# Transformer block: normalised rotary causal attention, then a routed sixteen-expert MoE

A Trainium2 kernel in raw Bass, and a series of changes to it. Each change is traced through the code, then its result is given.

The kernel normalises 1024 rows of width 256, runs causal attention in eight groups of two heads with rotary embedding, and then a sixteen-expert layer with top-4 routing. Most fp32 matmul operands (not those of `scores`) are split into a high part, copied by the scalar engine (the router weights' by the vector engine), and a low part, subtracted by Pool or the vector engine; `product` sums three of the four cross terms in PSUM. Five instruction streams run side by side: `sp` issues the DMAs, `pool` computes low parts and powers, `sc` copies and activates, `dve` does statistics, softmax and sums, and `pe` multiplies and transposes. The eight PSUM banks are shared under several names, such as `ps_v`, `ps_gu`, `ps_dn` and `XT_BANKS`. Counting semaphores alone order the streams: each producer adds one (a DMA 16), and most waits are for a count computed from group, pair, expert or norm index.

## The inputs

The reference program's inputs, by name, type and shape:

~~~text
L0_attn_x: float32 [4, 256, 256]
L0_attn_wq: float32 [256, 16, 128]
L0_attn_wk: float32 [256, 16, 128]
L0_attn_wv: float32 [256, 16, 128]
L0_attn_wo: float32 [16, 128, 256]
L0_ffn_router_weight: float32 [16, 256]
L0_ffn_router_bias: float32 [16]
L0_ffn_gate_up_proj: float32 [16, 256, 512]
L0_ffn_gate_up_proj_bias: float32 [16, 512]
L0_ffn_down_proj: float32 [16, 256, 256]
L0_ffn_down_proj_bias: float32 [16, 256]
~~~

## The kernel

This version passes the check below. Parts that the changes do not touch are left out, as marked.

~~~python
from contextlib import ExitStack
import numpy as np
import concourse.bass as bass
from concourse import mybir
F32 = mybir.dt.float32
F32R = mybir.dt.float32r
ALU = mybir.AluOpType
ACT = mybir.ActivationFunctionType
AX_X = mybir.AxisListType.X
P = 128
B, T, M = 4, 256, 256
H, D = 16, 128
E, DF, TOP = 16, 256, 4
N = B * T
KM = M // P
TILES = N // P
HALF = N // 2
GROUPS = H // 2
PAIRS = 2 * B
QK_CHUNKS = 8
LEAD = 4
EPS = 1e-5
NEG = -1e30
ALPHA, LIMIT = 1.702, 7.0
SENTINEL = -3.0e38
FILL = 3.0e38
def pair_head(p):
    return (p // 2) % 2
def pair_batch(p):
    return 2 * (p // 4) + p % 2
def block_kernel(nc, x_d, wq_d, wk_d, wv_d, wo_d, rw_d, rb_d, gu_d, gub_d, dn_d, dnb_d,
                 rope_cos_d, rope_sin_d, mask_d, ident_d, out_d):
    ctx = ExitStack()
    with ctx:
        def sb(name, shape, dt=F32):
            return ctx.enter_context(nc.sbuf_tensor(name, shape, dt))
        def sem(name):
            return ctx.enter_context(nc.semaphore(name))
# ... lines 39 to 65 left out
        V = sb("V", [P, B, 2, 2 * D])
# ... lines 67 to 108 left out
        bank = [ctx.enter_context(nc.psum_tensor(f"bank{i}", [P, 512], F32)) for i in range(8)]
        ps_qk = bank[0:2]
        ps_s, ps_pT, ps_oT, ps_v = bank[2:6]
        ps_r = bank[6:8]
        ps_gu = [bank[0:2], bank[2:4]]
        ps_dn = [bank[4:6], bank[6:8]]
        XT_BANKS = [bank[i] for i in (2, 3, 4, 6, 0, 1, 4, 5)]
        dma_x = [sem(f"dma_x{u}") for u in range(4)]
        dma_ident = sem("dma_ident")
        dma_rope = sem("dma_rope")
        dma_mask = sem("dma_mask")
        dma_small = sem("dma_small")
        dma_qk = [sem(f"dma_qk{a}") for a in range(2)]
        dma_v = sem("dma_v")
        dma_o = [sem(f"dma_o{a}") for a in range(2)]
        dma_gu = sem("dma_gu")
        dma_dn = sem("dma_dn")
        dma_out = sem("dma_out")
        pool_const = sem("pool_const")
        pool_rstd = sem("pool_rstd")
        pool_shift = sem("pool_shift")
        pool_sin = sem("pool_sin")
        pool_qk = [sem(f"pool_qk{a}") for a in range(2)]
        pool_v = sem("pool_v")
        pool_o = [sem(f"pool_o{a}") for a in range(2)]
        pool_gu = [sem(f"pool_gu{r}") for r in range(2)]
        pool_dn = sem("pool_dn")
        pool_act = sem("pool_act")
        act_norm = sem("act_norm")
        act_x = sem("act_x")
        act_moe = sem("act_moe")
        act_xT = sem("act_xT")
        act_logits = sem("act_logits")
        act_swap = sem("act_swap")
        act_exp = sem("act_exp")
        act_pT = sem("act_pT")
        act_v = sem("act_v")
# ... lines 146 to 164 left out
        dve_small = sem("dve_small")
        dve_route = sem("dve_route")
        dve_routeT = sem("dve_routeT")
        dve_gate = sem("dve_gate")
        dve_up = sem("dve_up")
        dve_act = sem("dve_act")
        dve_moe = sem("dve_moe")
        dve_out = sem("dve_out")
        pe_xT = sem("pe_xT")
        pe_qk = sem("pe_qk")
        pe_s = sem("pe_s")
        pe_pT = sem("pe_pT")
        pe_oT = sem("pe_oT")
# ... lines 178 to 185 left out
        pe_dn = sem("pe_dn")
        def halves_first(e):
            return isinstance(e, int) and e in (0, E - 1)
        def step_rc(e, q):
            return (q % 2, q // 2) if halves_first(e) else (q // 2, q % 2)
        NORMS = ([("x", u) for u in range(4)] + [("a", 0), ("a", 1), ("b", 0), ("b", 1), ("a", 2), ("a", 3), ("b", 2), ("b", 3)]
                 + [("moe", u) for u in range(4)])
        APPLIED = [n for n in NORMS if n[0] != "a"]
        V_CHUNK = {2: (0, 2), 3: (0, 3), 6: (1, 0), 7: (1, 1)}
# ... lines 195 to 203 left out
        def _(sp):
            def load_x(u):
                sp.dma_start(x[:, 2 * u:2 * u + 2, :], x_rows[:, 2 * u:2 * u + 2, :]).then_inc(dma_x[u], 16)
            def load_qk(a, g):
                sp.dma_start(raw_qk[a][:, 0, :, :], wq_cols[2 * g + a]).then_inc(dma_qk[a], 16)
                sp.dma_start(raw_qk[a][:, 1, :, :], wk_cols[2 * g + a]).then_inc(dma_qk[a], 16)
            def load_v(g):
                sp.dma_start(raw_v[:, :, :], wv_cols[g]).then_inc(dma_v, 16)
            def load_o(a, g):
                sp.dma_start(raw_o[a][:, :], wo_d[2 * g + a]).then_inc(dma_o[a], 16)
            load_x(0)
            load_x(1)
            load_qk(0, 0)
            sp.dma_start(ident[:, :], ident_d).then_inc(dma_ident, 16)
            load_x(2)
            sp.dma_start(rope_cos[:, :], rope_cos_d).then_inc(dma_rope, 16)
            sp.dma_start(rope_sin[:, :], rope_sin_d).then_inc(dma_rope, 16)
            load_qk(1, 0)
            load_x(3)
            load_v(0)
            sp.dma_start(mask[:, :], mask_d).then_inc(dma_mask, 16)
            load_o(0, 0)
            load_o(1, 0)
            sp.dma_start(rw[:, :], rw_d).then_inc(dma_small, 16)
            sp.dma_start(rb[:, :], rb_d.rearrange("(e o) -> e o", o=1)).then_inc(dma_small, 16)
            sp.dma_start(gub_rows[:, :], gub_d.rearrange("e (r c) -> (e r) c", r=2)).then_inc(dma_small, 16)
            sp.dma_start(dnb[:, :], dnb_d).then_inc(dma_small, 16)
            with sp.Fori(1, GROUPS) as g:
                sp.wait_ge(pool_qk[0], g)
                load_qk(0, g)
                sp.wait_ge(pool_qk[1], g)
                load_qk(1, g)
                sp.wait_ge(pool_v, g)
                load_v(g)
                sp.wait_ge(pool_o[0], g)
                load_o(0, g)
                sp.wait_ge(pool_o[1], g)
                load_o(1, g)
            sp.dma_start(raw_gu[:, :, :], gu_rows[0]).then_inc(dma_gu, 16)
            sp.dma_start(raw_dn[:, :, :], dn_rows[0]).then_inc(dma_dn, 16)
            with sp.Fori(1, E) as e:
                sp.wait_ge(pool_gu[0], e)
                sp.wait_ge(pool_gu[1], e)
                sp.dma_start(raw_gu[:, :, :], gu_rows[e]).then_inc(dma_gu, 16)
                sp.wait_ge(pool_dn, e)
                sp.dma_start(raw_dn[:, :, :], dn_rows[e]).then_inc(dma_dn, 16)
            for u in range(4):
                sp.wait_ge(dve_out, u + 1)
                sp.dma_start(out_rows[:, 2 * u:2 * u + 2, :], xn[:, 2 * u:2 * u + 2, :]).then_inc(dma_out, 16)
            sp.wait_ge(dma_out, 16 * 4)
        @block.gpsimd
        def _(pool):
            pool.memset(minus_half[:, :], -0.5).then_inc(pool_const, 1)
            pool.memset(attn[:, :, :], 0.0).then_inc(pool_const, 1)
            pool.memset(logits[:, :, E:E + 8], SENTINEL).then_inc(pool_const, 1)
            pool.wait_ge(pool_const, 1)
            def power(kind, u):
                n = NORMS.index((kind, u))
                cols = slice(2 * n, 2 * n + 2)
                pool.wait_ge(dve_var, n + 1)
                pool.tensor_tensor(rstd[:, cols], var_eps[:, cols], minus_half[:, :], ALU.pow).then_inc(pool_rstd, 1)
                pool.wait_ge(pool_rstd, n + 1)
                pool.tensor_tensor(shift[:, cols], minus_mean[:, cols], rstd[:, cols], ALU.mult).then_inc(pool_shift, 1)
            def low(out, raw, high, ready, n, done):
                pool.wait_ge(ready, n)
                pool.tensor_tensor(out, raw, high.bitcast(F32), ALU.subtract).then_inc(done, 1)
            def low_qk(a, g):
                low(qk_l[a][:, :, :, :], raw_qk[a][:, :, :, :], qk_h[a][:, :, :, :], act_qk[a], g + 1, pool_qk[a])
            def low_v(g):
                low(wv_l[:, :, :], raw_v[:, :, :], wv_h[:, :, :], act_wv, g + 1, pool_v)
            def low_o(a, g):
                low(wo_l[a][:, :], raw_o[a][:, :], wo_h[a][:, :], act_wo[a], g + 1, pool_o[a])
            def times_sine(n, w):
                pool.wait_ge(act_swap, n + 1)
                v = by_sin[:, w, :].rearrange("p (b t) -> p b t", b=2)
                pool.tensor_tensor(v, v, rope_sin[:, :].unsqueeze(1).broadcast_to([P, 2, T]), ALU.mult).then_inc(pool_sin, 1)
            def slot(g, p, last):
                if not (last and p >= QK_CHUNKS - LEAD):
                    times_sine(QK_CHUNKS * g + p + LEAD, p % 2)
                if p == 1:
                    low_o(1, g)
                if not last:
                    if p == 2:
                        low_qk(0, g + 1)
                    if p == 4:
                        low_qk(1, g + 1)
                    if p == 5:
                        low_v(g + 1)
                    if p == 7:
                        low_o(0, g + 1)
            power("x", 0)
            power("x", 1)
            low_qk(0, 0)
            power("x", 2)
            low_qk(1, 0)
            power("x", 3)
            pool.wait_ge(dma_rope, 32)
            for n in range(LEAD):
                times_sine(n, n % 2)
                if n == 1:
                    low_v(0)
            low_o(0, 0)
            with pool.Fori(0, GROUPS - 1) as g:
                for p in range(PAIRS):
                    slot(g, p, False)
            for p in range(PAIRS):
                slot(GROUPS - 1, p, True)
            def gu_view(r):
                return raw_gu[:, :, :].rearrange("p k (d s) -> p k s d", s=2)[:, :, :, r * P:(r + 1) * P]
            def low_gu(r, e):
                low(gu_l[r][:, :, :, :], gu_view(r), gu_h[r][:, :, :, :], act_gu[r], e + 1, pool_gu[r])
            def low_dn(e):
                low(dn_l[:, :, :], raw_dn[:, :, :], dn_h[:, :, :], act_dn, e + 1, pool_dn)
            low_gu(0, 0)
            for kind, u in NORMS[4:12]:
                power(kind, u)
                if (kind, u) == ("a", 0):
                    low_gu(1, 0)
                if (kind, u) == ("a", 1):
                    low_dn(0)
            def low_act(e, q):
                r, c = step_rc(e, q)
                pool.wait_ge(act_act, 4 * e + q + 1)
                pool.tensor_tensor(actT_l[:, r, c * HALF:(c + 1) * HALF], act[:, q % 2, :],
                                   actT_h[:, r, c * HALF:(c + 1) * HALF].bitcast(F32),
                                   ALU.subtract).then_inc(pool_act, 1)
            def expert(e):
                low_gu(1, e)
# ... lines 332 to 342 left out
                expert(e)
            low_gu(1, E - 1)
            low_act(E - 1, 0)
            low_act(E - 1, 1)
            low_dn(E - 1)
            low_act(E - 1, 2)
            low_act(E - 1, 3)
            for u in range(4):
                power("moe", u)
        @block.scalar
        def _(sc):
            def copy(out, in_):
                return sc.activation(out, in_, ACT.Copy)
            def high_qk(a, g, free=True):
                sc.wait_ge(dma_qk[a], 32 * g + 32)
                if free:
                    sc.wait_ge(pe_qk, QK_CHUNKS * g - 2 + 2 * a)
                copy(qk_h[a][:, :, :, :], raw_qk[a][:, :, :, :]).then_inc(act_qk[a], 1)
            def high_v(g, free=True):
                sc.wait_ge(dma_v, 16 * g + 16)
                if free:
                    sc.wait_ge(pe_v, 4 * g)
                copy(wv_h[:, :, :], raw_v[:, :, :]).then_inc(act_wv, 1)
            def high_o(a, g, free=True):
                sc.wait_ge(dma_o[a], 16 * g + 16)
                if free:
                    sc.wait_ge(pe_r, PAIRS * g - (0 if a else 2))
                copy(wo_h[a][:, :], raw_o[a][:, :]).then_inc(act_wo[a], 1)
            def swap(n, w):
                sc.wait_ge(dve_cos, n + 1)
                sc.wait_ge(dve_rope, n - 1) if not (isinstance(n, int) and n < 2) else None
                copy(by_sin[0:64, w, :], ps_qk[w][64:128, :])
                copy(by_sin[64:128, w, :], ps_qk[w][0:64, :]).then_inc(act_swap, 1)
            def softmax_exp(g, p):
                k = PAIRS * g + p
                sc.wait_ge(dve_max, k + 1)
                if not (isinstance(k, int) and k < 2):
                    sc.wait_ge(pe_pT, k - 1)
                for i, (lo, hi) in enumerate([(0, P), (P, P + T)]):
                    e = sc.activation(prob[:, p % 2, lo:hi], score[:, p % 2, lo:hi], ACT.Exp,
                                      bias=row_bias[:, p % 2, i:i + 1], scale=-1.0,
                                      accum_out=row_sum[:, p % 2, i:i + 1])
                e.then_inc(act_exp, 1)
            def values(m, b, free):
                sc.wait_ge(pe_v, m + 1)
                if free is not None:
                    sc.wait_ge(pe_oT, free)
                copy(V[:, b, :, :], ps_v[:, :].rearrange("p (s c) -> p s c", s=2)).then_inc(act_v, 1)
# ... lines 391 to 396 left out
            def probT_out(g, p):
                sc.wait_ge(pe_pT, PAIRS * g + p + 1)
                copy(probT[:, :], ps_pT[:, 0:P + T]).then_inc(act_pT, 1)
            def slot(g, p, first, last):
                if not (first and p == 0):
                    oT_high(g - (p == 0), (p - 1) % PAIRS)
                if not (last and p == PAIRS - 1):
                    softmax_exp(g + (p == PAIRS - 1), (p + 1) % PAIRS)
                probT_out(g, p)
                if not (last and p >= QK_CHUNKS - LEAD):
                    swap(QK_CHUNKS * g + p + LEAD, p % 2)
                if p in V_CHUNK and not (last and V_CHUNK[p][0]):
                    dg, b = V_CHUNK[p]
                    free = None if first and not dg else PAIRS * (g + dg - 1) + 4 * (b // 2) + 2 + b % 2 + 1
                    values(4 * (g + dg) + b, b, free)
                if p == 1:
                    high_o(1, g, not first)
                if not last:
                    if p == 2:
                        high_qk(0, g + 1)
                    if p == 4:
                        high_qk(1, g + 1)
                    if p == 5:
                        high_v(g + 1)
                    if p == 7:
                        high_o(0, g + 1)
            def normalise(kind, u, out, src, each_tile=None):
                n = NORMS.index((kind, u))
                sc.wait_ge(pool_shift, n + 1)
                for i in range(2):
                    m = sc.activation(out[:, 2 * u + i, :], src[:, 2 * u + i, :], ACT.Identity,
                                      bias=shift[:, 2 * n + i:2 * n + i + 1], scale=rstd[:, 2 * n + i:2 * n + i + 1])
                    if each_tile is not None:
                        m.then_inc(each_tile, 1)
                if each_tile is None:
                    m.then_inc(act_norm, 1)
            def shift_x(u):
                n = NORMS.index(("a", u))
                sc.wait_ge(pool_shift, n + 1)
                for i in range(2):
                    m = sc.activation(x[:, 2 * u + i, :], x[:, 2 * u + i, :], ACT.Identity, bias=shift[:, 2 * n + i:2 * n + i + 1])
                m.then_inc(act_x, 1)
            def xT_high(n, bank_of):
                sc.wait_ge(pe_xT, n + 1)
                c = (n % 4) * T
                copy(xT_h[:, :, c:c + T], bank_of[:, :].rearrange("p (k t) -> p k t", k=KM)).then_inc(act_xT, 1)
            normalise("x", 0, xn, x)
            high_qk(0, 0, False)
            normalise("x", 1, xn, x)
            xT_high(0, XT_BANKS[0])
            xT_high(1, XT_BANKS[1])
            high_qk(1, 0, False)
            normalise("x", 2, xn, x)
            swap(0, 0)
            normalise("x", 3, xn, x)
            swap(1, 1)
            high_v(0, False)
            xT_high(2, XT_BANKS[2])
            swap(2, 0)
            xT_high(3, XT_BANKS[3])
            swap(3, 1)
            high_o(0, 0, False)
            values(0, 0, None)
            softmax_exp(0, 0)
            values(1, 1, None)
            for p in range(PAIRS):
                slot(0, p, True, False)
            with sc.Fori(1, GROUPS - 1) as g:
                for p in range(PAIRS):
                    slot(g, p, False, False)
            def gu_view(r):
                return raw_gu[:, :, :].rearrange("p k (d s) -> p k s d", s=2)[:, :, :, r * P:(r + 1) * P]
            def high_gu(r, e, free=True):
                sc.wait_ge(dma_gu, 16 * e + 16)
                if free:
                    sc.wait_ge(pe_gu, 3 if isinstance(e, int) and e == 1 and r == 0 else 4 * e - 2 + 2 * r)
                for k in range(KM):
                    c = copy(gu_h[r][:, k, :, :], gu_view(r)[:, k, :, :])
                c.then_inc(act_gu[r], 1)
            def high_dn(e, free=True):
                sc.wait_ge(dma_dn, 16 * e + 16)
                if free:
                    sc.wait_ge(pe_dn, 4 * e)
                copy(dn_h[:, :, :], raw_dn[:, :, :]).then_inc(act_dn, 1)
            for p in range(4):
                slot(GROUPS - 1, p, False, True)
            for p in range(4, PAIRS):
                oT_high(GROUPS - 1, p - 1)
                if p == 4:
                    softmax_exp(GROUPS - 1, p + 1)
                probT_out(GROUPS - 1, p)
                if p + 2 < PAIRS:
                    softmax_exp(GROUPS - 1, p + 2)
                if p in (4, 6):
                    high_gu((p - 4) // 2, 0, False)
                if p == 7:
                    high_dn(0, False)
            oT_high(GROUPS - 1, PAIRS - 1)
            def gelu(e, q, first):
                s = 4 * e + q
                sc.wait_ge(dve_gate, s + 1)
                if not (first and q < 2):
                    sc.wait_ge(dve_act, s - 1)
                sc.activation(glu[:, q % 2, :], gate[:, q % 2, :], ACT.Gelu_apprx_sigmoid).then_inc(act_glu, 1)
            def act_high(e, q, first):
                s = 4 * e + q
                r, c = step_rc(e, q)
                sc.wait_ge(dve_act, s + 1)
                if not first:
                    sc.wait_ge(pe_dn, 4 * (e - 1) + 2 * c + 2)
                copy(actT_h[:, r, c * HALF:(c + 1) * HALF], act[:, q % 2, :]).then_inc(act_act, 1)
            def expert(e):
                high_gu(1, e)
# ... lines 510 to 513 left out
                gelu(e, 2, False)
                act_high(e, 1, False)
                high_dn(e)
                act_high(e, 2, False)
                gelu(e, 3, False)
                act_high(e, 3, False)
            normalise("b", 0, xn, x)
            xT_high(4, XT_BANKS[4])
            normalise("b", 1, xn, x)
            xT_high(5, XT_BANKS[5])
            normalise("b", 2, xn, x)
            normalise("b", 3, xn, x)
            xT_high(6, XT_BANKS[6])
            xT_high(7, XT_BANKS[7])
            gelu(0, 0, True)
            act_high(0, 0, True)
# ... lines 530 to 536 left out
            gelu(0, 2, True)
            sc.wait_ge(dve_small, 8)
            sc.activation(expo[:, :, :], shifted[:, :, :], ACT.Exp).then_inc(act_small, 1)
            act_high(0, 2, True)
# ... lines 541 to 544 left out
            high_gu(1, E - 1)
            for q in range(4):
                gelu(E - 1, q, False)
                act_high(E - 1, q, False)
                if q == 1:
                    high_dn(E - 1)
                shift_x(q)
            for u in range(4):
                normalise("moe", u, moe, moe, act_moe)
        @block.vector
        def _(dve):
            steps = [0]
            def chain(ins):
                steps[0] += 1
                ins.then_inc(dve_stat, 1)
                dve.wait_ge(dve_stat, steps[0])
            def row_stats(src, kind, u):
                n = NORMS.index((kind, u))
                tiles = slice(2 * u, 2 * u + 2)
# ... lines 564 to 570 left out
                dve.tensor_scalar(minus_mean[:, cols], mean_var[:, tiles, 0], -1.0, None, ALU.mult)
                dve.tensor_scalar(var_eps[:, cols], mean_var[:, tiles, 1], EPS, None, ALU.add).then_inc(dve_var, 1)
            def xT_low(n):
                dve.wait_ge(act_xT, n + 1)
                c = (n % 4) * T
                dve.tensor_tensor(xT_l[:, :, c:c + T], XT_BANKS[n][:, :].rearrange("p (k t) -> p k t", k=KM),
                                  xT_h[:, :, c:c + T].bitcast(F32), ALU.subtract).then_inc(dve_xT, 1)
            for u in range(4):
                dve.wait_ge(dma_x[u], 16)
# ... lines 580 to 583 left out
            def cosine(n, w):
                dve.wait_ge(pe_qk, n + 1)
                if not (isinstance(n, int) and n < 2):
                    dve.wait_ge(dve_rope, n - 1)
# ... lines 588 to 590 left out
            def rotate(n, w, j, free):
                dve.wait_ge(pool_sin, n + 1)
                dve.wait_ge(dve_cos, n + 1)
                if free is not None:
                    dve.wait_ge(pe_s, free)
                dve.tensor_tensor(qkT[:, w, j, :], by_cos[:, w, :], by_sin[:, w, :], ALU.add).then_inc(dve_rope, 1)
            def await_scores(g, p):
                k = PAIRS * g + p
                dve.wait_ge(pe_s, k + 1)
                if not (isinstance(k, int) and k < 2):
                    dve.wait_ge(act_exp, k - 1)
                dve.memset(row_sum[:, p % 2, :], 0.0)
            def row_max(p):
                for i, (lo, hi) in enumerate([(0, P), (P, P + T)]):
                    m = dve.tensor_tensor_reduce(score[:, p % 2, lo:hi], ps_s[:, lo:hi], mask[:, P:T] if i == 0 else mask[:, :],
                                                 -1.0 / D, FILL, ALU.add, ALU.min, row_bias[:, p % 2, i:i + 1])
                m.then_inc(dve_max, 1)
# ... lines 608 to 616 left out
            def oT_low(g, p):
                dve.wait_ge(act_oT, PAIRS * g + p + 1)
                dve.tensor_tensor(oT_l[:, p % 2, :], ps_oT[:, 0:T], oT_h[:, p % 2, :].bitcast(F32),
                                  ALU.subtract).then_inc(dve_oT, 1)
            def add_attn(g, p):
                dve.wait_ge(pe_r, PAIRS * g + p + 1)
                b = pair_batch(p)
                v = attn[:, 2 * b:2 * b + 2, :]
                dve.tensor_tensor(v, ps_r[b % 2][:, :].rearrange("p (s m) -> p s m", s=2), v, ALU.add).then_inc(dve_attn, 1)
            def slot(g, p, first, last):
                if not (last and p == PAIRS - 1):
                    await_scores(g + (p == PAIRS - 1), (p + 1) % PAIRS)
                    row_max((p + 1) % PAIRS)
                if not (first and p == 0):
                    oT_low(g - (p == 0), (p - 1) % PAIRS)
                if not (last and p > QK_CHUNKS - LEAD):
                    n, unit = QK_CHUNKS * g + p + LEAD - 1, (p + LEAD - 1) // 2
                    free = None if first and unit < 4 else PAIRS * g + 2 * unit - 6
                    rotate(n, (p + 1) % 2, unit % 4, free)
                if not (last and p >= QK_CHUNKS - LEAD):
                    cosine(QK_CHUNKS * g + p + LEAD, p % 2)
                if not (last and p == PAIRS - 1):
                    normalise_prob(g + (p == PAIRS - 1), (p + 1) % PAIRS)
                if not (first and p < 2) and pair_head((p - 2) % PAIRS):
                    add_attn(g - (p < 2), (p - 2) % PAIRS)
            dve.wait_ge(dma_rope, 32)
            for n in range(LEAD):
                cosine(n, n % 2)
                if n >= 1:
                    rotate(n - 1, (n - 1) % 2, (n - 1) // 2, None)
            xT_low(2)
            xT_low(3)
            await_scores(0, 0)
            dve.wait_ge(dma_mask, 16)
            row_max(0)
            normalise_prob(0, 0)
            dve.wait_ge(pool_const, 3)
            for p in range(PAIRS):
# ... lines 655 to 658 left out
            def attn_stats(u):
                dve.wait_ge(dve_attn, 4 * (GROUPS - 1) + u + 1)
                row_stats(attn, "a", u)
            def residual(u):
                n = NORMS.index(("a", u))
                dve.wait_ge(pool_rstd, n + 1)
                for i in range(2):
                    m = dve.scalar_tensor_tensor(out=x[:, 2 * u + i, :], in0=attn[:, 2 * u + i, :],
                                                 scalar=rstd[:, 2 * n + i:2 * n + i + 1], in1=x[:, 2 * u + i, :],
                                                 op0=ALU.mult, op1=ALU.add)
                chain(m)
                row_stats(x, "b", u)
            def small_tables():
                dve.wait_ge(pe_small, 1)
                dve.tensor_copy(gate_bias[:, :], ps_v[:, 0:2 * E])
                dve.tensor_scalar(up_bias[:, :], ps_v[:, 2 * E:4 * E], 1.0, None, ALU.add)
                dve.tensor_copy(rwT_h[:, :, :], ps_v[:, 4 * E:6 * E].rearrange("p (k e) -> p k e", k=KM)).then_inc(dve_small, 1)
                dve.wait_ge(dve_small, 1)
                dve.tensor_tensor(rwT_l[:, :, :], ps_v[:, 4 * E:6 * E].rearrange("p (k e) -> p k e", k=KM),
                                  rwT_h[:, :, :].bitcast(F32), ALU.subtract).then_inc(dve_small, 1)
            for p in range(4):
                slot(GROUPS - 1, p, False, True)
            for p in range(4, PAIRS):
                ahead = p + (1 if p == 4 else 2)
                if ahead < PAIRS:
                    await_scores(GROUPS - 1, ahead)
                    row_max(ahead)
                if p == 5:
                    small_tables()
                oT_low(GROUPS - 1, p - 1)
                if p == 4:
                    rotate(QK_CHUNKS * GROUPS - 1, 1, 3, PAIRS * GROUPS - 8)
                if p + 1 < PAIRS:
                    normalise_prob(GROUPS - 1, p + 1)
                if p == 4:
                    await_scores(GROUPS - 1, p + 2)
                    row_max(p + 2)
                if p < 6:
                    add_attn(GROUPS - 1, p - 2)
                if p in (5, 6):
                    attn_stats(p - 5)
            residual(0)
            oT_low(GROUPS - 1, PAIRS - 1)
            residual(1)
            add_attn(GROUPS - 1, PAIRS - 2)
            attn_stats(2)
            xT_low(4)
            add_attn(GROUPS - 1, PAIRS - 1)
            attn_stats(3)
            xT_low(5)
            residual(2)
            residual(3)
            def router():
                dve.wait_ge(pe_logits, 1)
                dve.tensor_copy(logits[:, :, 0:E], bank[6][:, 0:TILES * E].rearrange("p (t e) -> p t e", e=E)).then_inc(dve_small, 1)
                dve.wait_ge(dve_small, 3)
                for t in range(TILES):
                    m = dve.max(best[:, t, :], logits[:, t, 0:E])
                m.then_inc(dve_small, 1)
                dve.wait_ge(dve_small, 4)
                dve.memset(best[:, :, TOP:8], SENTINEL).then_inc(dve_small, 1)
                dve.wait_ge(dve_small, 5)
                for t in range(TILES):
                    m = dve.match_replace(marked[:, t, :], best[:, t, :], logits[:, t, :], FILL)
                m.then_inc(dve_small, 1)
                dve.wait_ge(dve_small, 6)
                dve.tensor_tensor(chosen[:, :, :], marked[:, :, 0:E], logits[:, :, 0:E], ALU.not_equal).then_inc(dve_small, 1)
                dve.tensor_tensor(shifted[:, :, :], logits[:, :, 0:E], best[:, :, 0:1].broadcast_to([P, TILES, E]),
                                  ALU.subtract).then_inc(dve_small, 1)
                dve.wait_ge(act_small, 1)
                dve.wait_ge(dve_small, 8)
                dve.tensor_tensor(weight[:, :, :], expo[:, :, :], chosen[:, :, :], ALU.mult).then_inc(dve_small, 1)
                dve.wait_ge(dve_small, 9)
                dve.tensor_reduce(wsum[:, :], weight[:, :, :], AX_X, ALU.add).then_inc(dve_small, 1)
                dve.wait_ge(dve_small, 10)
                dve.reciprocal(wrec[:, :], wsum[:, :]).then_inc(dve_small, 1)
                dve.wait_ge(dve_small, 11)
                dve.tensor_tensor(route[:, :, :], weight[:, :, :], wrec[:, :].unsqueeze(2).broadcast_to([P, TILES, E]),
                                  ALU.mult).then_inc(dve_route, 1)
            def turned_route():
                for c in range(2):
                    dve.wait_ge(pe_routeT, c + 1)
                    dve.tensor_copy(routeT[:, c * HALF:(c + 1) * HALF], bank[4 + c][0:E, :]).then_inc(dve_routeT, 1)
            def start_moe():
                for u in range(4):
                    dve.wait_ge(pe_dnb, u + 1)
                    dve.tensor_copy(moe[:, 2 * u:2 * u + 2, :], bank[4 + u][:, :].rearrange("p (s m) -> p s m", s=2)).then_inc(dve_moe, 1)
                dve.wait_ge(dve_moe, 4)
            def add_moe(e, c, batches=(0, 1)):
                for w in batches:
                    dve.wait_ge(pe_dn, 4 * e + 2 * c + w + 1)
                    if not (isinstance(e, int) and e == 0):
                        dve.wait_ge(dve_moe, 4 * e + 2 * c + w + 1)
                    for s in range(2):
                        t = 4 * c + 2 * w + s
                        m = dve.scalar_tensor_tensor(out=moe[:, t, :], in0=ps_dn[c][w][:, s * M:(s + 1) * M],
                                                     scalar=route[:, t, bass.ds(e, 1)], in1=moe[:, t, :],
                                                     op0=ALU.mult, op1=ALU.add)
                    m.then_inc(dve_moe, 1)
# ... lines 758 to 769 left out
            def gated(e, q, first):
# ... lines 771 to 773 left out
                if not (first and q < 2):
                    dve.wait_ge(pool_act, s - 1)
                dve.scalar_tensor_tensor(out=act[:, q % 2, :], in0=up[:, q % 2, :], scalar=1.0 + LIMIT,
                                         in1=glu[:, q % 2, :], op0=ALU.min, op1=ALU.mult).then_inc(dve_act, 1)
# ... lines 778 to 807 left out
                expert(e)
            for q in range(4):
                clamp(E - 1, q, False)
                gated(E - 1, q, False)
                if q < 2:
                    add_moe(E - 2, q)
            def finish(u):
                dve.wait_ge(act_x, u + 1)
                for t in (2 * u, 2 * u + 1):
                    dve.wait_ge(act_moe, t + 1)
                    m = dve.tensor_tensor(xn[:, t, :], moe[:, t, :], x[:, t, :], ALU.add)
                m.then_inc(dve_out, 1)
            for u in range(4):
                add_moe(E - 1, u // 2, [u % 2])
                dve.wait_ge(dve_moe, 4 * E + u + 1)
                row_stats(moe, "moe", u)
                if u >= 1:
                    finish(u - 1)
            finish(3)
        @block.tensor
        def _(pe):
            def product(out, pairs, first=True, last=True):
                terms = [t for lh, ll, rh, rl in pairs for t in ((lh, rh), (lh, rl), (ll, rh))]
                for i, (lhs, rhs) in enumerate(terms):
                    m = pe.matmul(out, lhs, rhs, start=first and i == 0, stop=last and i == len(terms) - 1,
                                  skip_group_check=not (first and last))
                return m
            def turn_rows(kind, u, n):
                pe.wait_ge(act_norm, APPLIED.index((kind, u)) + 1)
                for s in range(2):
                    for k in range(KM):
                        m = pe.transpose(XT_BANKS[n][:, k * T + s * P:k * T + (s + 1) * P],
                                         xn[:, 2 * u + s, k * P:(k + 1) * P], ident[:, :])
                m.then_inc(pe_xT, 1)
            def qk_chunk(n, w, a, c, group, free):
                pe.wait_ge(pool_qk[a], group + 1)
                if free:
                    pe.wait_ge(act_swap, n - 1)
                cols = slice(c * HALF, (c + 1) * HALF)
                product(ps_qk[w][:, :], [(qk_h[a][:, w, k, :], qk_l[a][:, w, k, :], xT_h[:, k, cols], xT_l[:, k, cols])
                                         for k in range(KM)]).then_inc(pe_qk, 1)
            def v_chunk(m, b, group, free):
                pe.wait_ge(pool_v, group + 1)
                if free:
                    pe.wait_ge(act_v, m)
                for s in range(2):
                    cols = slice((2 * b + s) * P, (2 * b + s + 1) * P)
                    v = product(ps_v[:, s * T:(s + 1) * T], [(xT_h[:, k, cols], xT_l[:, k, cols], wv_h[:, k, :], wv_l[:, k, :])
                                                             for k in range(KM)])
                v.then_inc(pe_v, 1)
            def scores(g, p, free):
                j, o = p // 2, (p % 2) * T
                if p % 2 == 0:
                    pe.wait_ge(dve_rope, QK_CHUNKS * g + 2 * j + 2)
                if free:
                    pe.wait_ge(dve_max, PAIRS * g + p)
                pe.matmul(ps_s[:, 0:P], qkT[:, 0, j, o:o + P], qkT[:, 1, j, o:o + P], start=True, stop=True)
                pe.matmul(ps_s[:, P:P + T], qkT[:, 0, j, o + P:o + T], qkT[:, 1, j, o:o + T],
                          start=True, stop=True).then_inc(pe_s, 1)
            def turn_prob(g, p, free):
                pe.wait_ge(dve_norm, PAIRS * g + p + 1)
                if free:
                    pe.wait_ge(act_pT, PAIRS * g + p)
                for i in range(3):
                    m = pe.transpose(ps_pT[:, i * P:(i + 1) * P], prob[:, p % 2, i * P:(i + 1) * P], ident[:, :])
                m.then_inc(pe_pT, 1)
# ... lines 874 to 892 left out
                                first=(a == 0 and s == 0), last=(a == 1))
                m.then_inc(pe_r, 1)
            def slot(g, p, first, last):
                if not (last and p >= QK_CHUNKS - LEAD):
                    unit = (p + LEAD) // 2
                    qk_chunk(QK_CHUNKS * g + p + LEAD, p % 2, unit % 2, (unit // 2) % 2, g + (unit >= 4), True)
                early = last and p > QK_CHUNKS - LEAD
                if early and p < PAIRS - 2:
                    scores(g, p + 2, True)
                turn_prob(g, p, not (first and p == 0))
                if not (first and p == 0):
                    output_rows(g - (p == 0), (p - 1) % PAIRS, first and p != 0)
                if not early:
                    scores(g + (p >= PAIRS - 2), (p + 2) % PAIRS, True)
                if p in V_CHUNK and not (last and V_CHUNK[p][0]):
                    dg, b = V_CHUNK[p]
                    v_chunk(4 * (g + dg) + b, b, g + dg, True)
                weigh_values(g, p, not (first and p == 0))
            pe.wait_ge(dma_ident, 16)
            turn_rows("x", 0, 0)
            turn_rows("x", 1, 1)
            pe.wait_ge(dve_xT, 2)
            qk_chunk(0, 0, 0, 0, 0, False)
            qk_chunk(1, 1, 0, 0, 0, False)
            turn_rows("x", 2, 2)
            qk_chunk(2, 0, 1, 0, 0, True)
            turn_rows("x", 3, 3)
            qk_chunk(3, 1, 1, 0, 0, True)
            v_chunk(0, 0, 0, False)
            scores(0, 0, False)
            v_chunk(1, 1, 0, True)
            pe.wait_ge(dve_xT, 4)
            scores(0, 1, True)
            for p in range(PAIRS):
                slot(0, p, True, False)
            with pe.Fori(1, GROUPS - 1) as g:
                for p in range(PAIRS):
                    slot(g, p, False, False)
            for p in range(PAIRS):
                slot(GROUPS - 1, p, False, True)
                if p == 4:
                    pe.wait_ge(act_v, 4 * GROUPS)
                    pe.wait_ge(dma_small, 64)
                    for s in range(2):
# ... lines 937 to 941 left out
            output_rows(GROUPS - 1, PAIRS - 1, False)
            def gate_up(e, q, free):
                r, c = step_rc(e, q)
                pe.wait_ge(pool_gu[r], e + 1)
                if free:
                    pe.wait_ge(dve_up, 4 * e + q - 1)
                cols = slice(c * HALF, (c + 1) * HALF)
                for w in range(2):
                    m = product(ps_gu[q % 2][w][:, :],
                                [(gu_h[r][:, k, w, :], gu_l[r][:, k, w, :], xT_h[:, k, cols], xT_l[:, k, cols])
                                 for k in range(KM)])
                m.then_inc(pe_gu, 1)
            def down(e, c):
                if c == 0:
                    pe.wait_ge(pool_dn, e + 1)
                if halves_first(e):
                    pe.wait_ge(pool_act, 4 * e + 2 * c + 2)
                else:
                    pe.wait_ge(pool_act, 4 * e + c + 3)
                for w in range(2):
                    pe.wait_ge(dve_moe, 4 * e + 2 * c + w + 1)
                    for s in range(2):
                        t = 4 * c + 2 * w + s
                        cols = slice(t * P, (t + 1) * P)
                        m = product(ps_dn[c][w][:, s * M:(s + 1) * M],
                                    [(actT_h[:, r, cols], actT_l[:, r, cols], dn_h[:, r, :], dn_l[:, r, :]) for r in range(2)])
                    m.then_inc(pe_dn, 1)
            def expert(e):
                for q in range(4):
                    gate_up(e, q, True)
                    if q in (1, 2):
                        down(e - 1, q - 1)
            turn_rows("b", 0, 4)
            turn_rows("b", 1, 5)
            pe.wait_ge(dve_xT, 6)
            gate_up(0, 0, False)
            pe.wait_ge(dve_small, 2)
            turn_rows("b", 2, 6)
            turn_rows("b", 3, 7)
            gate_up(0, 1, False)
            pe.wait_ge(dve_xT, 8)
            for c in range(2):
                cols = slice(c * HALF, (c + 1) * HALF)
                product(bank[6 + c][0:E, :], [(rwT_h[:, k, :], rwT_l[:, k, :], xT_h[:, k, cols], xT_l[:, k, cols])
                                              for k in range(KM)]).then_inc(pe_logitsT, 1)
            gate_up(0, 2, True)
            pe.wait_ge(act_logits, 2)
# ... lines 989 to 1017 left out
_INS = ["L0_attn_x", "L0_attn_wq", "L0_attn_wk", "L0_attn_wv", "L0_attn_wo", "L0_ffn_router_weight", "L0_ffn_router_bias",
# ... lines 1019 to 1032 left out
def kernel(**inputs):
# ... lines 1034 to 1038 left out
    for name, a in {**given, **_tables()}.items():
        arrays[f"in_{name}_dram"] = a
        args.append(nc.dram_tensor(f"in_{name}_dram", a.shape, mybir.dt.from_np(a.dtype), kind="ExternalInput").ap())
    args.append(nc.dram_tensor("out_0_dram", (B, T, M), F32, kind="ExternalOutput").ap())
# ... lines 1043 to 1046 left out
~~~

## The check

Each version is built for the chip and then run in the instruction-level simulator with its race detector on. The run must end, and the outputs must be finite and agree with the reference within bounds. A version can fail by a data race (a PSUM bank conflict among them), a semaphore race, a deadlock, NaN or inf, wrong values, a read of memory that it has not written, or a refusal by the build. The simulator fills memory that was never written with NaN and refuses most reads of bytes that still belong to an earlier tile.

## Change 1, to the kernel above

~~~diff
--- before.py
+++ after.py
@@ -136,7 +136,6 @@
         pool_act = sem("pool_act")
         act_norm = sem("act_norm")
         act_x = sem("act_x")
-        act_moe = sem("act_moe")
         act_xT = sem("act_xT")
         act_logits = sem("act_logits")
         act_swap = sem("act_swap")
@@ -168,6 +167,7 @@
         dve_gate = sem("dve_gate")
         dve_up = sem("dve_up")
         dve_act = sem("dve_act")
+        dve_low = sem("dve_low")
         dve_moe = sem("dve_moe")
         dve_out = sem("dve_out")
         pe_xT = sem("pe_xT")
@@ -346,7 +346,6 @@
             low_act(E - 1, 1)
             low_dn(E - 1)
             low_act(E - 1, 2)
-            low_act(E - 1, 3)
             for u in range(4):
                 power("moe", u)
         @block.scalar
@@ -420,16 +419,13 @@
                         high_v(g + 1)
                     if p == 7:
                         high_o(0, g + 1)
-            def normalise(kind, u, out, src, each_tile=None):
+            def normalise(kind, u, out, src):
                 n = NORMS.index((kind, u))
                 sc.wait_ge(pool_shift, n + 1)
                 for i in range(2):
                     m = sc.activation(out[:, 2 * u + i, :], src[:, 2 * u + i, :], ACT.Identity,
                                       bias=shift[:, 2 * n + i:2 * n + i + 1], scale=rstd[:, 2 * n + i:2 * n + i + 1])
-                    if each_tile is not None:
-                        m.then_inc(each_tile, 1)
-                if each_tile is None:
-                    m.then_inc(act_norm, 1)
+                m.then_inc(act_norm, 1)
             def shift_x(u):
                 n = NORMS.index(("a", u))
                 sc.wait_ge(pool_shift, n + 1)
@@ -550,7 +546,7 @@
                     high_dn(E - 1)
                 shift_x(q)
             for u in range(4):
-                normalise("moe", u, moe, moe, act_moe)
+                normalise("moe", u, moe, moe)
         @block.vector
         def _(dve):
             steps = [0]
@@ -683,8 +679,6 @@
                 if ahead < PAIRS:
                     await_scores(GROUPS - 1, ahead)
                     row_max(ahead)
-                if p == 5:
-                    small_tables()
                 oT_low(GROUPS - 1, p - 1)
                 if p == 4:
                     rotate(QK_CHUNKS * GROUPS - 1, 1, 3, PAIRS * GROUPS - 8)
@@ -700,6 +694,7 @@
             residual(0)
             oT_low(GROUPS - 1, PAIRS - 1)
             residual(1)
+            small_tables()
             add_attn(GROUPS - 1, PAIRS - 2)
             attn_stats(2)
             xT_low(4)
@@ -811,12 +806,14 @@
                 gated(E - 1, q, False)
                 if q < 2:
                     add_moe(E - 2, q)
+            dve.wait_ge(act_act, 4 * E)
+            dve.tensor_tensor(actT_l[:, 1, HALF:N], act[:, 1, :], actT_h[:, 1, HALF:N].bitcast(F32),
+                              ALU.subtract).then_inc(dve_low, 1)
             def finish(u):
+                dve.wait_ge(act_norm, APPLIED.index(("moe", u)) + 1)
                 dve.wait_ge(act_x, u + 1)
-                for t in (2 * u, 2 * u + 1):
-                    dve.wait_ge(act_moe, t + 1)
-                    m = dve.tensor_tensor(xn[:, t, :], moe[:, t, :], x[:, t, :], ALU.add)
-                m.then_inc(dve_out, 1)
+                tiles = slice(2 * u, 2 * u + 2)
+                dve.tensor_tensor(xn[:, tiles, :], moe[:, tiles, :], x[:, tiles, :], ALU.add).then_inc(dve_out, 1)
             for u in range(4):
                 add_moe(E - 1, u // 2, [u % 2])
                 dve.wait_ge(dve_moe, 4 * E + u + 1)
@@ -954,7 +951,10 @@
             def down(e, c):
                 if c == 0:
                     pe.wait_ge(pool_dn, e + 1)
-                if halves_first(e):
+                if c and halves_first(e) and e:
+                    pe.wait_ge(pool_act, 4 * e + 3)
+                    pe.wait_ge(dve_low, 1)
+                elif halves_first(e):
                     pe.wait_ge(pool_act, 4 * e + 2 * c + 2)
                 else:
                     pe.wait_ge(pool_act, 4 * e + c + 3)
~~~

The change moves the last `low_act` to the vector engine under `dve_low`, makes `finish` work on tile pairs after `act_norm` instead of `act_moe`, and runs `small_tables` after `residual(1)`. Two things are to be checked: whether `down(E - 1, 1)` waits for every quarter of `actT_l` it reads, and whether `small_tables` reads `ps_v` before that bank is written again.

`down(E - 1, 1)` reads rows r = 0 and r = 1 of `actT_l` in columns 512 to 1023, which `step_rc(E - 1, q)` assigns to q = 2 and q = 3. Four counts for each of fifteen earlier experts put `pool_act` at 60, and the three `low_act` calls left for `E - 1` make 61, 62 and 63. `pe.wait_ge(pool_act, 4 * e + 3)` asks for 63, which covers q = 2. For q = 3 the vector engine waits for `act_act` 64, from `act_high(E - 1, 3)`, and then raises `dve_low` to the awaited 1. That `act_high` had waited for `pe_dn` 60, so expert 14 has finished reading the quarter. `down(0, 1)` has e = 0 and keeps its wait for 4.

`small_tables` raises `dve_small` to 2 with its last read of `ps_v`, `bank[5]`. The next writer is `turn_rows("b", 3, 7)`, because `XT_BANKS[7]` is `bank[5]`, and `pe.wait_ge(dve_small, 2)` stands before it. The vector steps up to `residual(1)` await nothing issued behind that wait.

In `finish`, `act_norm` 9 + u follows four "x", four "b" and u + 1 "moe" calls.

Verdict: it passes the check.

Result: the version passed the check.

## Change 2, on top of change 1

~~~diff
--- before.py
+++ after.py
@@ -315,10 +315,9 @@
             def low_dn(e):
                 low(dn_l[:, :, :], raw_dn[:, :, :], dn_h[:, :, :], act_dn, e + 1, pool_dn)
             low_gu(0, 0)
+            low_gu(1, 0)
             for kind, u in NORMS[4:12]:
                 power(kind, u)
-                if (kind, u) == ("a", 0):
-                    low_gu(1, 0)
                 if (kind, u) == ("a", 1):
                     low_dn(0)
             def low_act(e, q):
@@ -483,10 +482,10 @@
                 probT_out(GROUPS - 1, p)
                 if p + 2 < PAIRS:
                     softmax_exp(GROUPS - 1, p + 2)
-                if p in (4, 6):
-                    high_gu((p - 4) // 2, 0, False)
-                if p == 7:
-                    high_dn(0, False)
+                if p in (4, 5):
+                    high_gu(p - 4, 0, False)
+                if p in (6, 7):
+                    normalise("a", p - 6, attn, attn)
             oT_high(GROUPS - 1, PAIRS - 1)
             def gelu(e, q, first):
                 s = 4 * e + q
@@ -513,9 +512,12 @@
                 act_high(e, 2, False)
                 gelu(e, 3, False)
                 act_high(e, 3, False)
+            high_dn(0, False)
             normalise("b", 0, xn, x)
+            normalise("a", 2, attn, attn)
             xT_high(4, XT_BANKS[4])
             normalise("b", 1, xn, x)
+            normalise("a", 3, attn, attn)
             xT_high(5, XT_BANKS[5])
             normalise("b", 2, xn, x)
             normalise("b", 3, xn, x)
@@ -675,20 +677,19 @@
             for p in range(4):
                 slot(GROUPS - 1, p, False, True)
             for p in range(4, PAIRS):
-                ahead = p + (1 if p == 4 else 2)
-                if ahead < PAIRS:
-                    await_scores(GROUPS - 1, ahead)
-                    row_max(ahead)
+                if p == 4:
+                    await_scores(GROUPS - 1, p + 1)
+                    row_max(p + 1)
                 oT_low(GROUPS - 1, p - 1)
                 if p == 4:
                     rotate(QK_CHUNKS * GROUPS - 1, 1, 3, PAIRS * GROUPS - 8)
+                if p < 6:
+                    add_attn(GROUPS - 1, p - 2)
                 if p + 1 < PAIRS:
                     normalise_prob(GROUPS - 1, p + 1)
-                if p == 4:
+                if p + 2 < PAIRS:
                     await_scores(GROUPS - 1, p + 2)
                     row_max(p + 2)
-                if p < 6:
-                    add_attn(GROUPS - 1, p - 2)
                 if p in (5, 6):
                     attn_stats(p - 5)
             residual(0)
@@ -697,9 +698,9 @@
             small_tables()
             add_attn(GROUPS - 1, PAIRS - 2)
             attn_stats(2)
-            xT_low(4)
             add_attn(GROUPS - 1, PAIRS - 1)
             attn_stats(3)
+            xT_low(4)
             xT_low(5)
             residual(2)
             residual(3)
~~~

The change adds in-place `normalise("a", u, attn, attn)` calls on the scalar engine and reorders `high_gu`, `high_dn`, `low_gu(1, 0)` and the vector engine's last-group steps. Two things are to be checked: whether `residual` and `shift_x` apply each normalisation of `attn` exactly once and in order with these calls, and whether every `act_norm` wait counted through `APPLIED` matches the increments.

`residual(u)` adds `rstd` times `attn` to `x`, and `shift_x(u)` later adds `shift`, so these two together already apply one whole normalisation of `attn`. The new `normalise("a", u, attn, attn)` writes scale and shift into `attn` itself, while both older steps stay. The scale and the shift are thus applied twice. That fault shows only when the outputs are compared at the end.

`normalise` adds one to `act_norm` whatever its kind, while `APPLIED` leaves out every "a". Four "x" calls make 4. In the last group `normalise("a", p - 6, attn, attn)` then makes 5 at p = 6 and 6 at p = 7, before the scalar engine comes to `normalise("b", 0, xn, x)`.

`turn_rows("b", 0, 4)` waits for `act_norm` 5, so it passes on the "a" count and transposes `xn` rows that can still hold the "x" result. `normalise("b", 0, xn, x)` waits only for `pool_shift` 7, which comes from the statistics of `residual(0)`; nothing tells the scalar engine that the transposes have read. Its write of `xn` is unordered against them, and this is met long before any output exists.

Verdict: it fails with a data race.

Result: the version failed with a data race.

~~~text
RaceCondition: Single-core race (core 0)
WRITE(xn) without proper synchronization with prior op READ(xn) which is PE instruction #1621, but this WRITE is only synchronized with PE instructions through #1614.
Prior Instruction I-3063 :  PE Matmult wait:S[act_norm]>=5 out=[dt.float32@bank0_set:[[512, 128], [1, 128]]] in=[dt.float32@ident_set:[[128, 128], [1, 128]], dt.float32@xn_set:[[2048, 128], [1, 128]]] start_tensor_calc=True stop_tensor_calc=True is_transpose=True tile_size=(128, 128) tile_position=(0, 0) 
Current Instruction I-852 : ACT Activation wait:S[pool_shift]>=7 out=[dt.float32@xn_set:[[2048, 128], [1, 256]]] in=[dt.float32@x_set:[[2048, 128], [1, 256]], dt.float32@shift_set+12:[[32, 128], [1, 1]], dt.float32@rstd_set+12:[[32, 128], [1, 1]], 0] func=ActivationFunctionType.Identity 
~~~

## Change 3, to the kernel above

~~~diff
--- before.py
+++ after.py
@@ -297,11 +297,10 @@
             power("x", 2)
             low_qk(1, 0)
             power("x", 3)
+            low_v(0)
             pool.wait_ge(dma_rope, 32)
             for n in range(LEAD):
                 times_sine(n, n % 2)
-                if n == 1:
-                    low_v(0)
             low_o(0, 0)
             with pool.Fori(0, GROUPS - 1) as g:
                 for p in range(PAIRS):
@@ -447,18 +446,18 @@
             xT_high(1, XT_BANKS[1])
             high_qk(1, 0, False)
             normalise("x", 2, xn, x)
+            high_v(0, False)
+            normalise("x", 3, xn, x)
             swap(0, 0)
-            normalise("x", 3, xn, x)
+            xT_high(2, XT_BANKS[2])
             swap(1, 1)
-            high_v(0, False)
-            xT_high(2, XT_BANKS[2])
+            values(0, 0, None)
+            xT_high(3, XT_BANKS[3])
             swap(2, 0)
-            xT_high(3, XT_BANKS[3])
             swap(3, 1)
+            values(1, 1, None)
             high_o(0, 0, False)
-            values(0, 0, None)
             softmax_exp(0, 0)
-            values(1, 1, None)
             for p in range(PAIRS):
                 slot(0, p, True, False)
             with sc.Fori(1, GROUPS - 1) as g:
@@ -644,8 +643,8 @@
                 cosine(n, n % 2)
                 if n >= 1:
                     rotate(n - 1, (n - 1) % 2, (n - 1) // 2, None)
-            xT_low(2)
-            xT_low(3)
+                    if n < 3:
+                        xT_low(n + 1)
             await_scores(0, 0)
             dve.wait_ge(dma_mask, 16)
             row_max(0)
@@ -821,9 +820,10 @@
                 add_moe(E - 1, u // 2, [u % 2])
                 dve.wait_ge(dve_moe, 4 * E + u + 1)
                 row_stats(moe, "moe", u)
-                if u >= 1:
-                    finish(u - 1)
-            finish(3)
+                if u == 1:
+                    finish(0)
+            for u in range(1, 4):
+                finish(u)
         @block.tensor
         def _(pe):
             def product(out, pairs, first=True, last=True):
@@ -911,16 +911,23 @@
             pe.wait_ge(dma_ident, 16)
             turn_rows("x", 0, 0)
             turn_rows("x", 1, 1)
-            pe.wait_ge(dve_xT, 2)
-            qk_chunk(0, 0, 0, 0, 0, False)
-            qk_chunk(1, 1, 0, 0, 0, False)
+            pe.wait_ge(pool_qk[0], 1)
+            for b in range(2):
+                pe.wait_ge(dve_xT, b + 1)
+                cols = slice(b * T, (b + 1) * T)
+                for w in range(2):
+                    m = product(ps_qk[w][:, cols], [(qk_h[0][:, w, k, :], qk_l[0][:, w, k, :], xT_h[:, k, cols], xT_l[:, k, cols])
+                                                    for k in range(KM)])
+                    if b == 1:
+                        m.then_inc(pe_qk, 1)
             turn_rows("x", 2, 2)
+            v_chunk(0, 0, 0, False)
             qk_chunk(2, 0, 1, 0, 0, True)
             turn_rows("x", 3, 3)
             qk_chunk(3, 1, 1, 0, 0, True)
-            v_chunk(0, 0, 0, False)
+            v_chunk(1, 1, 0, True)
+            pe.wait_ge(dve_xT, 4)
             scores(0, 0, False)
-            v_chunk(1, 1, 0, True)
             pe.wait_ge(dve_xT, 4)
             scores(0, 1, True)
             for p in range(PAIRS):
@@ -973,8 +980,14 @@
                         down(e - 1, q - 1)
             turn_rows("b", 0, 4)
             turn_rows("b", 1, 5)
-            pe.wait_ge(dve_xT, 6)
-            gate_up(0, 0, False)
+            pe.wait_ge(pool_gu[0], 1)
+            for b in range(2):
+                pe.wait_ge(dve_xT, 5 + b)
+                cols = slice(b * T, (b + 1) * T)
+                for w in range(2):
+                    m = product(ps_gu[0][w][:, cols], [(gu_h[0][:, k, w, :], gu_l[0][:, k, w, :], xT_h[:, k, cols], xT_l[:, k, cols])
+                                                       for k in range(KM)])
+            m.then_inc(pe_gu, 1)
             pe.wait_ge(dve_small, 2)
             turn_rows("b", 2, 6)
             turn_rows("b", 3, 7)
~~~

The change splits the first query/key projection and `gate_up(0, 0)` into column halves that start per `dve_xT` count, and reorders start-up and `finish`. Two things are to be checked: whether the start-up waits of all engines can be met in their new orders, and whether each half written to `ps_gu[0]` touches only banks whose `XT_BANKS` contents have been read.

On the scalar queue `swap(0, 0)` now follows `high_v(0, False)` and `normalise("x", 3, xn, x)`. These need `dma_v` 16 and `pool_shift` 4; of the scalar engine, Pool's way to `power("x", 3)` needs the two `high_qk` copies, which are earlier. `v_chunk(0, 0, 0, False)` needs `pool_v` 1, from `low_v(0)` after that `high_v`. `qk_chunk(2, 0, 1, 0, 0, True)` needs `act_swap` 1, and `swap(0, 0)` needs only the first split product's cosine. `xT_low(2)` waits for `act_xT` 3, from `xT_high(2, XT_BANKS[2])` just behind that swap. The start-up waits can be met.

`ps_gu[0]` is `bank[0:2]`, and `XT_BANKS[4]` and `XT_BANKS[5]` are `bank[0]` and `bank[1]`. `turn_rows("b", 1, 5)` fills all 512 columns of `bank[1]`, which `xT_high(5, XT_BANKS[5])` and then `xT_low(5)` read; only the latter brings `dve_xT` to 6.

The loop's first half waits for `5 + b` = 5, which proves `bank[0]` read and nothing more. At w = 1 it then writes columns 0 to 255 of `bank[1]`, unordered against the scalar engine's read there. The Trainium skill's page on PSUM calls such a shared bank a collision, and the overwritten columns are transposed rows still wanted.

Verdict: it fails with a data race.

Result: the version failed with a data race.

~~~text
PsumBankConflict: PSUM bank conflict (core 0): Activation READ(bank1) and the earlier PE WRITE(bank1) both use PSUM bank 1, partitions 0-31, and nothing orders them: the earlier instruction is PE instruction #1648 and engine Activation is only synchronized with PE instructions through #1640. Two engines may not access one 2048-byte PSUM bank within the same 32-partition quadrant at the same time, reads included and whether or not their bytes overlap (here partitions 0-127 on PE and 0-127 on Activation): the bank is one single-ported RAM per partition and the hardware does not arbitrate. On trn2 the NEFF runs to completion and NRT reports TRAINIUM_NC_ERROR_TYPE_PSUM_COLLISION (NRT_EXEC_COMPLETED_WITH_ERR, code 1004), a colliding read can return corrupted data and a colliding Activation or DVE write is mostly dropped; measured for every pairing of a PE write, an Activation read or write and a DVE read or write in one block, clean across quadrants and across banks. Order the two with a semaphore wait, or put them on different banks. (neuron-cc's scheduler fences such pairs, in a pass concourse does not run; Tile serializes the accesses to each PSUM bank.)
[cut]
~~~

## Change 4, on top of change 1

~~~diff
--- before.py
+++ after.py
@@ -893,7 +893,7 @@
                 if not (last and p >= QK_CHUNKS - LEAD):
                     unit = (p + LEAD) // 2
                     qk_chunk(QK_CHUNKS * g + p + LEAD, p % 2, unit % 2, (unit // 2) % 2, g + (unit >= 4), True)
-                early = last and p > QK_CHUNKS - LEAD
+                early = last and p >= QK_CHUNKS - LEAD
                 if early and p < PAIRS - 2:
                     scores(g, p + 2, True)
                 turn_prob(g, p, not (first and p == 0))
~~~

The change makes `early` true from `p == QK_CHUNKS - LEAD`, so in the last group `scores(g, 6)` is issued before `turn_prob(g, 4)`. Two things are to be checked: whether the `dve_rope` and `dve_max` counts that `scores(g, 6)` awaits can be reached without the tensor work now behind it, and whether each pair's `scores` is still issued exactly once.

`scores(g, 6)` with g = 7 and j = 3 waits for `dve_rope` 64 and `dve_max` 62. The 62nd `dve_max` is `row_max(5)`, which opens the vector engine's p = 4 pass. Its `await_scores` needs `pe_s` 62, from `scores(g, 5)` in tensor slot 3, and `act_exp` 60, from scalar slot 2.

The 64th `dve_rope` is `rotate(QK_CHUNKS * GROUPS - 1, 1, 3, PAIRS * GROUPS - 8)` in the same pass. It needs `pe_s` 56, `dve_cos` 64 and `pool_sin` 64; the cosine, swap and sine of chunk 63 all belong to slot 3. The `oT_low` between them needs `act_oT` 60, for pair 3. The scalar engine's p = 4 pass starts with that `oT_high`, ahead of `probT_out(GROUPS - 1, p)`, the first step there to need `turn_prob(g, 4)`; pair 3's `weigh_values` closed tensor slot 3. Neither count depends on tensor work now behind `scores(g, 6)`.

Slots 6 and 7 of group 6 issue pairs 0 and 1 of group 7. Its slots 0 to 3 issue pairs 2 to 5 through `if not early:`. Slots 4 and 5 issue 6 and 7 through the early branch, and `p < PAIRS - 2` stops slots 6 and 7. Each pair is issued once.

Verdict: it passes the check.

Result: the version passed the check.

## Change 5, to the kernel above

~~~diff
--- before.py
+++ after.py
@@ -517,9 +517,12 @@
                 act_high(e, 2, False)
                 gelu(e, 3, False)
                 act_high(e, 3, False)
+            high_dn(0, False)
             normalise("b", 0, xn, x)
+            normalise("a", 2, attn, attn)
             xT_high(4, XT_BANKS[4])
             normalise("b", 1, xn, x)
+            normalise("a", 3, attn, attn)
             xT_high(5, XT_BANKS[5])
             normalise("b", 2, xn, x)
             normalise("b", 3, xn, x)
@@ -548,9 +551,8 @@
                 act_high(E - 1, q, False)
                 if q == 1:
                     high_dn(E - 1)
-                shift_x(q)
             for u in range(4):
-                normalise("moe", u, moe, moe, act_moe)
+                normalise("moe", u, moe, moe)
         @block.vector
         def _(dve):
             steps = [0]
~~~

The change adds `high_dn(0, False)` and two in-place `normalise("a", u, attn, attn)` calls before the experts, removes the `shift_x(q)` calls, and drops `act_moe` from the final `normalise`. Two things are to be checked: whether the `act_x` and `act_moe` counts awaited in `finish` are reached, and whether the `act_norm` and `act_dn` counts still mean what their waiters assume.

`act_x` is raised only in `shift_x`, whose calls are removed, and `act_moe` was raised only through the argument that `normalise("moe", u, moe, moe)` no longer passes. `finish` still waits for `act_x` u + 1 and `act_moe` t + 1, counts that stay 0. The vector engine would park there, but the first `finish` stands near the end of its stream, behind fifteen experts and half of the last.

`act_norm` also shifts: `normalise("a", 2, attn, attn)` takes count 6, which `turn_rows("b", 1, 5)` reads as the second "b". That lies behind `normalise("b", 0, xn, x)` on the scalar queue, and the new `high_dn(0, False)` lies in front of it.

The last group already calls `high_dn(0, False)` at p = 7, which brings `act_dn` to 1 and lets Pool's `low_dn(0)` read `dn_h`. Pool comes to that read only after `power("a", 1)`. The second call skips its `pe_dn` wait and needs `dma_dn` 16, long met, so it rewrites `dn_h` with nothing awaited from `pool_dn`. Pool's read and this write are unordered. Since `sp` reloads `raw_dn` once `pool_dn` is 1, the second copy can even take expert 1's rows. This race is met before the other faults.

Verdict: it fails with a data race.

Result: the version failed with a data race.

~~~text
RaceCondition: Single-core race (core 0)
WRITE(dn_h) without proper synchronization with prior op READ(dn_h) which is Pool instruction #127, but this WRITE is only synchronized with Pool instructions through #120.
Prior Instruction I-262 :  PL TensorTensor wait:S[act_dn]>=1 out=[dt.float32r@dn_l_set:[[512, 128], [1, 512]]] in=[dt.float32@raw_dn_set:[[512, 128], [1, 512]], dt.float32@dn_h_set:[[512, 128], [1, 512]]] op=AluOpType.subtract  update:S[pool_dn]++1
Current Instruction I-848 : ACT Activation wait:S[dma_dn]>=16 out=[dt.float32r@dn_h_set:[[512, 128], [1, 512]]] in=[dt.float32@raw_dn_set:[[512, 128], [1, 512]], 0, 1, 0] func=ActivationFunctionType.Copy  update:S[act_dn]++1
~~~
